# A change to a kernel

A Trainium2 kernel in raw Bass. Each change is traced through the code before it is run; then its result is given, and at the end why.

## The inputs

From the reference program:

~~~python
kernel_name = 'mk_gnn_resnorm_d2_gnn_r32_619fd0'
~~~

The reference program's inputs, by name, type and shape:

~~~text
x: float32 [3125, 128]
src: int32 [100000]
dst: int32 [100000]
edge_weight: float32 [100000]
L0_gnn_Wm: float32 [257, 128]
L0_gnn_bm: float32 [128]
L0_gnn_W1: float32 [256, 128]
L0_gnn_b1: float32 [128]
L0_gnn_W2: float32 [128, 128]
L0_gnn_b2: float32 [128]
L1_gnn_W1l: float32 [256, 128]
L1_gnn_b1l: float32 [256]
L1_gnn_W1r: float32 [256, 128]
L1_gnn_W2l: float32 [128, 256]
L1_gnn_b2l: float32 [128]
L1_gnn_W2r: float32 [128, 256]
~~~

## The kernel

This version passes the check below. Parts that the changes do not touch are left out, as marked.

~~~python
import concourse.bass as bass
from concourse import mybir
from contextlib import ExitStack
P = 128
N = 3125
F = 128
HID2 = 256
E = 100000
NT = -(-N // P)
LASTN = N - (NT - 1) * P
SB = 256
NS = -(-E // SB)
LASTE = E - (NS - 1) * SB
NG = -(-NS // 2)
BB = -(-NS // P)
BLAST = NS - (BB - 1) * P
EW = 2 * NG * SB
W = 13
COLS = NT * W
AW = N + W
AWORDS = NT * AW // 2
HR = 4
GR = 4
MR = 2
WR = 2
RC = 16
XG = 4
NX = -(-NT // XG)
NODST = 4095
BIG = 1.7e38
EPS = 1e-5
SLACK = 32
NBL = -(-N // 512)
LATE = NT - 3
ORDER = (5, 0, 1, 2, 3, 4, 6)
STARTS = "a superbatch's first destination node, which is below N"
def size(t):
    return LASTN if t == NT - 1 else P
# ... lines 39 to 45 stand in the diff
        s = 32 * p + 38
        for q in range(p):
            made.append((s, p, 4 * q, 4 * q + 4, True))
            s += 3
        s = max(s, 32 * p + 49)
        for j in range(p + 1):
            made.append((s, j, 4 * p, 4 * p + 4, j == 0))
            s += 2
    for j in range(5):
# ... lines 55 to 61 stand in the diff
    return len(supers(g)) * SB
def gnn_kernel(nc, x, src, dst, w, Wm, bm, W1, b1, W2, b2, W1lT, b1l, W1rT, W2lT, b2l, W2rT, out):
    f32, i32, bf16, f16 = mybir.dt.float32, mybir.dt.int32, mybir.dt.bfloat16, mybir.dt.float16
    ALU, ACT = mybir.AluOpType, mybir.ActivationFunctionType
    def dram(name, shape, dt=f32):
        return nc.dram_tensor(name, shape, dt, kind="Internal").ap()
    zs_d = dram("zs_d", [NT * P, F])
    x1_d = dram("x1_d", [NT * P, F])
    r_d = dram("r_d", [NT * P, F])
    g_d = dram("g_d", [NT * P, F])
    parts_d = dram("parts_d", [NT * P, 3 * F], bf16)
    zr_d = dram("zr_d", [2 * P, NT * P])
    scale_d = dram("scale_d", [1, NT * P])
    mask_d = dram("mask_d", [1, EW + SB], bf16)
    wp_d = dram("wp_d", [3, EW], bf16)
    ww_d = dram("ww_d", [3, F], bf16)
    run_d = dram("run_d", [EW, F])
    ctx = ExitStack()
    with ctx:
        def sb(name, shape, dt=f32):
            return ctx.enter_context(nc.sbuf_tensor(name, shape, dt))
        def sem(name):
            return ctx.enter_context(nc.semaphore(name))
        def carve(base, *shapes):
            at, views = 0, []
            for dt, *dims in shapes:
# ... lines 88 to 105 left out
            assert at <= base.shape[1], (at, base.shape)
            return views
        ident = sb("ident", [P, P])
        ones_b = sb("ones_b", [P, P], bf16)
        one_r = sb("one_r", [1, 1])
        eps = sb("eps", [P, 1])
        scale_c = sb("scale_c", [P, NT])
        large = sb("large", [P, 1], i32)
        cols = sb("cols", [P, 5])
        b2_c = sb("b2_c", [P, F])
        ww9 = sb("ww9", [P, F], bf16)
        w1a, w1b, wc, w2 = (sb(n, [P, F]) for n in ("w1a", "w1b", "wc", "w2"))
        w1r = sb("w1r", [P, HID2])
        st = sb("st", [P, 2, 6])
        mv = sb("mv", [P, 2, 2])
        sd = sb("sd", [P, 2])
        rs = sb("rs", [P, 2])
        bm_c, b1_c, c0_c, b1l_c = cols[:, 0:1], cols[:, 1:2], cols[:, 2:3], cols[:, 3:5]
        adj_w = sb("adj_w", [P, AWORDS])
        adj = adj_w[:, :].bitcast(bf16).rearrange("p (h n) -> p h n", n=AW)
        (xin, xT, zs_s, dst_i, src_i, w_s, dst_f, src_f, hi_i, hi_f, lo_f, rel, key_f, ends_f, key3_f, key2_f, res,
         wp_s, mask_s, io_i, num_i, num_f, dn_i, dn_f, bad, over, ws, wd, wdT, ww_row, ww_res, ww_p, none_s) = carve(
            adj_w,
            (f32, NT, F), (f32, NT * P), (f32, NT, F),
            (i32, BB, SB), (i32, BB, SB), (f32, BB, SB), (f32, BB, SB), (f32, BB, SB), (i32, BB, SB), (f32, BB, SB),
            (f32, BB, SB), (f32, BB, SB), (f32, BB, SB), (f32, BB, SB), (f32, BB, SB), (f32, BB, P), (f32, BB, SB),
# ... lines 132 to 138 stand in the diff
            area,
            (f32, AW), (f32, F), (f32, P), (bf16, P), (f32, P), (f32, P), (bf16, 3, F), (f32, 2, P), (f32, P), (bf16, WR, 512),
# ... lines 141 to 147 stand in the diff
        (_, x1g, gres, b2b, _, w1l, w2_0, gparts, late, w2_1, scT, zrT, hB) = carve(
            area,
            (f32, AW), (f32, 2, 2, F), (f32, 2, F), (f32, F), (f32, 384 - F), (f32, HID2), (f32, HID2),
            (bf16, NT, 3 * F), (bf16, NT - 20, 3 * F), (f32, HID2), (f32, 512), (f32, 2, 512), (f32, 2, 2, 512))
        w2lr = (w2_0, w2_1)
        def part(h):
            return gparts[:, h, :] if h < 20 else late[:, h - 20, :]
        xr_last = gparts[:, NT - 1, :].bitcast(f32)[:, 0:F]
        def x_rows(t):
            return xr_last if t == NT - 1 else xr
        hT_last = gparts[:, NT - 2, :].bitcast(f32)[:, 0:F]
        def hid(t):
            return hT_last if t == NT - 1 else hT
        rx, yv, yo = carve(area, (f32, 3, F), (f32, 3, F), (f32, 3, F))
        (q_idx, q_mask, q_wp, q_on, q_rows, q_S, q_carry, q_out, node_i, node, q_dst_i, q_dst, q_junk, q_acc, q_cnt, q_has, q_scl,
         q_end, q_e, q_x, q_xT, q_a, q_aT, q_h, q_y, q_o, q_r, q_wd, q_w1l, q_w2l, q_w2r, q_bm, q_b2l, q_one) = carve(
            adj_w,
            (i32, 2), (bf16, SB), (bf16, SB), (f32, SB), (f32, 2, F), (f32, SB), (f32, 1), (f32, 2, P), (i32, NT), (f32, NT),
            (i32, SB), (f32, SB), (f32, 2 * NT, SB), (f32, 2, NT), (f32, 2, NT), (f32, NT), (f32, NT),
            (i32, NT), (f32, F), (f32, F), (f32, P), (f32, F), (f32, P), (f32, 2, P), (f32, F), (f32, F), (f32, F),
            (f32, F), (f32, HID2), (f32, 2, F), (f32, 2, F), (f32, F), (f32, F), (f32, P))
        bank = [ctx.enter_context(nc.psum_tensor(f"bank{i}", [P, 512], f32)) for i in range(8)]
        T_BANK, S_BANK, L_BANK, A_BANK, M0, M1 = bank[0:2], bank[2], bank[3], bank[4:6], bank[6], bank[7]
        clean, consts, order = sem("clean"), sem("consts"), sem("order")
        l_x = [sem(f"l_x{i}") for i in range(4)]
        l_src, l_dst, l_w, l_next, l_starts, l_ws, l_par, l_ww = (
# ... lines 174 to 184 left out
        l_mask = [sem(f"l_mask{i}") for i in range(MR)]
        l_wp = [sem(f"l_wp{i}") for i in range(WR)]
        l_quad, piece_ps, acc_sb = sem("l_quad"), sem("piece_ps"), sem("acc_sb")
        t_ps, scanned, sT_ps, st_sb = sem("t_ps"), sem("scanned"), sem("sT_ps"), sem("st_sb")
        made, picked, ae_ps, ae_sb = sem("made"), sem("picked"), sem("ae_ps"), sem("ae_sb")
        l_xr, xr_sb, deg_ps, scale_sb, scale_st = (
            sem(n) for n in ("l_xr", "xr_sb", "deg_ps", "scale_sb", "scale_st"))
        v_ps, hid_sb, o_ps, y_sb, var_sb, sd_sb = (sem(n) for n in ("v_ps", "hid_sb", "o_ps", "y_sb", "var_sb", "sd_sb"))
# ... lines 193 to 203 left out
        q_begin, q_noded, q_noted, q_in = sem("q_begin"), sem("q_noded"), sem("q_noted"), [sem(f"q_in{q}") for q in range(3)]
        q_counted, q_tile = sem("q_counted"), [sem(f"q_tile{q}") for q in range(3)]
        q_got = [sem(f"q_got{q}") for q in range(3)]
        q_ends = [sem(f"q_ends{q}") for q in range(3)]
        q_pe, q_act, q_dve = sem("q_pe"), sem("q_act"), sem("q_dve")
        block = ctx.enter_context(nc.Block())
        IN, LANDED = 96, 32
        PE_RUN, ACT_RUN, DVE_RUN = 2 * NS, NS, 3 * NS + 1
        PE_TILE, ACT_TILE, DVE_TILE = (5, 3, 0), (4, 2, 1), (7, 2, 5)
        DVE_COUNT = 3 * NS + 5
        def pe_at(q):
            return q * PE_RUN + NT * sum(PE_TILE[:q])
        def act_at(q):
            return q * ACT_RUN + NT * sum(ACT_TILE[:q])
        def dve_at(q):
            return 1 + q * DVE_RUN + NT * sum(DVE_TILE[:q]) + (DVE_COUNT if q else 0)
        def by_shape(eng, usual, general):
            eng.wait_ge(large_ready, 1)
            is_large = eng.value_load(large[0:1, 0:1], min_val=0, max_val=P)
            with eng.If(is_large):
                general()
            with eng.Else():
                usual()
        def tiled(table, t, m):
            return table[t * P:(t + m) * P, :].rearrange("(t p) f -> p t f", p=P)
        def slots(k, off):
# ... lines 230 to 236 stand in the diff
        def pieces(k, off=0):
            return [(c, *p) for c, p in enumerate(PIECES) if p[0] + off == k]
        def width(j):
            return min(512, N - 512 * j)
        @block.sync
        def _(sp):
            for i in range(3):
                sp.dma_start(xin[:, 8 * i:8 * i + 8, :], tiled(x, 8 * i, 8)).then_inc(l_x[i], 16)
            sp.dma_start(xin[0:LASTN, NT - 1, :], x[(NT - 1) * P:N, :]).then_inc(l_x[3], 16)
            sp.dma_start(ws[:, :], Wm[F:2 * F, :]).then_inc(l_ws, 16)
            sp.dma_start(ww_row[0:1, :], Wm[2 * F:2 * F + 1, :]).then_inc(l_ww, 16)
            for tile, table in ((wd[:, :], Wm[0:F, :]), (w1a[:, :], W1[0:F, :]), (w1b[:, :], W1[F:2 * F, :]), (w2[:, :], W2),
                                (w1r[:, :], W1rT), (bm_c, bm.rearrange("(p o) -> p o", o=1)),
                                (b1_c, b1.rearrange("(p o) -> p o", o=1)), (b1l_c[:, 0:1], b1l[0:P].rearrange("(p o) -> p o", o=1)),
                                (b1l_c[:, 1:2], b1l[P:HID2].rearrange("(p o) -> p o", o=1)),
                                (b2_c[:, :], b2.rearrange("(o f) -> o f", o=1).broadcast_to([P, F]))):
                sp.dma_start(tile, table).then_inc(l_par, 16)
            sp.wait_ge(ww_ready, 1)
            sp.dma_start(ww_d.rearrange("a f -> (a f)").rearrange("(o n) -> o n", o=1),
                         ww_p[0:1, :, :].rearrange("p a f -> p (a f)")).then_inc(ww_stored, 16)
            def store_rows(j):
                t, m = XG * j, min(XG, NT - XG * j)
                sp.wait_ge(zs_sb, j + 1)
                if size(t) == P:
                    sp.dma_start(tiled(zs_d, t, m), zs_s[:, t:t + m, :]).then_inc(zs_st, 16)
                else:
# ... lines 263 to 292 left out
            def usual():
                def load_edges(g):
                    n, i = edges(g), g % MR
                    if g >= MR:
                        sp.wait_ge(scanned, g - MR + 1)
                    sp.dma_start(mask[:, i, 0:n], mask_d[0:1, 512 * g:512 * g + n].broadcast_to([P, n])).then_inc(l_mask[i], 16)
# ... lines 299 to 325 left out
                for k in range(NG + 5):
                    if k < NG:
# ... lines 328 to 340 left out
                sp.wait_ge(picked, NG)
                sp.wait_ge(t_ps, NG)
# ... lines 343 to 345 left out
                sp.wait_ge(ae_ps, NS)
# ... lines 347 to 477 left out
        def _(act):
# ... lines 479 to 495 left out
            nc.scalar.copy(src_f[:, :, :], src_i[:, :, :]).then_inc(src_f_ready, 1)
            act.wait_ge(l_dst, 48)
            nc.scalar.copy(dst_f[:, :, :], dst_i[:, :, :]).then_inc(dst_f_ready, 1)
            def copy_xT(j):
                a, b = 512 * j, min(512 * j + 512, N)
                act.wait_ge(x_T, j + 1)
                nc.scalar.copy(xT[:, a:b], bank[2 + j % 2][:, 0:b - a]).then_inc(x_sb, 1)
# ... lines 503 to 505 left out
            nc.scalar.copy(wp_s[:, 0, :, :], w_s[:, :, :]).then_inc(w_high, 1)
# ... lines 507 to 509 left out
            nc.scalar.copy(wp_s[:, 1, :, :], res[:, :, :]).then_inc(w_mid, 1)
            for j in range(4, NX):
                copy_xT(j)
            for n, (u, tile) in enumerate(((0, lo_n), (1, lo_n), (0, key_n), (1, key_n), (0, key3_n), (1, key3_n))):
                act.wait_ge(nat_T, n + 1)
                nc.scalar.copy(tile[:, u, 0:NS], bank[(6, 7, 0, 1)[n % 4]][:, 0:NS]).then_inc(nat_sb, 1)
            act.wait_ge(nat_T, 7)
            nc.scalar.copy(key2_n[:, 0:NS], bank[0][:, 0:NS]).then_inc(nat_sb, 1)
            act.wait_ge(wd_T, 1)
            nc.scalar.copy(wdT[:, :], bank[5][:, 0:P]).then_inc(wd_sb, 1)
            act.wait_ge(l_starts, 32)
            act.wait_ge(zs_st, 16 * NX)
            act.wait_ge(wp_st, 16 * 3 * BB)
            act.wait_ge(mask_st, 16 * (BB + 1))
            act.wait_ge(large_ready, 1)
            act.wait_ge(wc_sb, 1)
            def usual():
                starts = []
                def adjacent(g):
                    for s in supers(g):
                        if s % RC == 0:
                            starts[:] = nc.values_load_multi_w_load_instructions(
                                d0_r[:, s:min(s + RC, NS)], engines=[mybir.EngineType.Activation], min_val=0, max_val=N - 1,
                                skip_runtime_bounds_check_because=STARTS)[1]
                        at = starts[s % RC]
                        act.wait_ge(ae_ps, s + 1)
                        if s:
                            act.wait_ge(ae_sb, s)
                        nc.scalar.copy(adj[:, :, bass.ds(at, W)], A_BANK[s % 2][:, 0:COLS].rearrange("p (h w) -> p h w", w=W))
                        nc.scalar.copy(aggT[:, bass.ds(at, W)], A_BANK[s % 2][:, 384:384 + W]).then_inc(ae_sb, 1)
# ... lines 540 to 548 stand in the diff
                def root(t):
                    act.wait_ge(var_sb, t + 1)
                    nc.scalar.activation(sd[0:size(t), 0:1], mv[0:size(t), 0, 1:2], ACT.Sqrt, bias=eps[0:size(t), :]).then_inc(sd_sb, 1)
                def copy_x1T(t):
                    act.wait_ge(x1_T, t + 1)
                    if t:
                        act.wait_ge(zr_st, 16 * t)
                    nc.scalar.copy(zr[:, 0, 0:size(t)], M0[:, 384:384 + size(t)]).then_inc(x1T_sb, 1)
                def copy_zr(t):
                    act.wait_ge(zr_ps, t + 1)
                    for a in range(2):
                        last = nc.scalar.activation(zr[:, a, 0:size(t)], M1[:, (2 + a) * P:(2 + a) * P + size(t)], ACT.Identity, bias=b1l_c[:, a:a + 1])
# ... lines 561 to 569 stand in the diff
                        copy_x1T(t)
                    for t in tiles(k, 9):
                        root(t)
                    for t in tiles(k, 4):
                        copy_xr(t)
                def relu(i):
                    j = ORDER[i]
                    act.wait_ge(h1_pre, i + 1)
                    nc.scalar.activation(hB[:, i % 2, :, 0:width(j)], hB[:, i % 2, :, 0:width(j)], ACT.Relu).then_inc(h1_sb, 1)
                def of_pair(n, i):
                    t, m = PAIRS[n]
                    return gparts[0:size(t), t:t + m, i * F:(i + 1) * F]
                def split(n):
                    t, m = PAIRS[n]
                    k = size(t)
                    act.wait_ge(gr_ps, n + 1)
                    nc.scalar.copy(of_pair(n, 0), bank[5 + n % 3][0:k, 0:m * HID2].rearrange("p (t f) -> p t f", f=HID2)[:, :, 0:F]).then_inc(g_high, 1)
                    act.wait_ge(g_rest, n + 1)
                    nc.scalar.copy(of_pair(n, 1), gres[0:k, 0:m, :]).then_inc(g_mid, 1)
                for j in range(NBL + 1):
                    if j < NBL:
                        relu(j)
                    for n in pairs_of(j - 1):
                        split(n)
                for t in range(NT):
                    act.wait_ge(z_var, t + 1)
                    nc.scalar.activation(sd[0:size(t), t % 2:t % 2 + 1], mv[0:size(t), t % 2, 1:2], ACT.Sqrt,
                                         bias=eps[0:size(t), :]).then_inc(z_sd, 1)
            def general():
                def run(q, i):
                    act.wait_ge(q_pe, i * 2 + (pe_at(q) + 2))
                    nc.scalar.copy(q_out[:, :, :], bank[1][:, 0:SB].rearrange("p (u f) -> p u f", f=F)).then_inc(q_act, 1)
# ... lines 602 to 609 left out
                for t in range(NT):
                    k, at = size(t), pe_at(0) + PE_RUN + 5 * t
                    act.wait_ge(q_pe, at + 1)
                    nc.scalar.copy(q_xT[:, 0:k], bank[0][:, 0:k]).then_inc(q_act, 1)
                    act.wait_ge(q_pe, at + 3)
                    nc.scalar.copy(q_aT[:, 0:k], bank[2][:, 0:k]).then_inc(q_act, 1)
# ... lines 616 to 620 left out
                for t in range(NT):
                    k, at = size(t), pe_at(1) + PE_RUN + 3 * t
                    act.wait_ge(q_pe, at + 1)
                    nc.scalar.copy(q_xT[:, 0:k], bank[0][:, 0:k])
                    nc.scalar.copy(q_aT[:, 0:k], bank[2][:, 0:k]).then_inc(q_act, 1)
# ... lines 626 to 636 left out
        def _(pool):
# ... lines 638 to 640 left out
            nc.gpsimd.affine_select(out=ident[:, :], in_=ident[:, :], compare_op=ALU.not_equal, fill=1.0, base=0,
# ... lines 642 to 653 left out
            def usual():
                for g in range(GR, NG):
# ... lines 656 to 688 left out
        def _(dve):
# ... lines 690 to 698 left out
            nc.vector.memset(ident[:, :], 0.0).then_inc(clean, 1)
# ... lines 700 to 709 left out
            nc.vector.tensor_copy(i_rel[:, 0:W], io_i[:, 1:W + 1])
# ... lines 711 to 734 left out
            nc.vector.scalar_tensor_tensor(key_f[:, :, :], hi_f[:, :, :], float(W), rel[:, :, :], ALU.mult, ALU.add).then_inc(rows_ready[1], 1)
# ... lines 736 to 760 left out
            link(nc.vector.tensor_scalar(bad[:, 0, :], bad[:, 0, :], float(W - 1), None, ALU.is_gt))
            nc.vector.tensor_reduce(over[:, 0:1], bad[:, :, 0:BB - 1], mybir.AxisListType.XY, ALU.add)
            link(nc.vector.tensor_reduce(over[0:BLAST, 1:2], bad[0:BLAST, :, BB - 1:BB], mybir.AxisListType.XY, ALU.add))
            link(nc.vector.tensor_reduce(over[:, 3:4], over[:, 0:3], mybir.AxisListType.X, ALU.add))
            nc.vector.tensor_scalar(over[:, 3:4], over[:, 3:4], 1.0, None, ALU.min).then_inc(bad_ready, 1)
            dve.wait_ge(bad_ps, 1)
            nc.vector.tensor_copy(large[0:1, 0:1], bank[4][0:1, 0:1]).then_inc(large_ready, 1)
            dve.wait_ge(wc_ps, 1)
            nc.vector.tensor_copy(c0_c, bank[5][:, 256:257])
            nc.vector.tensor_copy(wc[:, :], bank[5][:, P:2 * P]).then_inc(wc_sb, 1)
            dve.wait_ge(nat_sb, 7)
            def usual():
                def one_hots(g):
                    for s in supers(g):
                        if s >= HR:
                            dve.wait_ge(ae_ps, s - HR + 2)
                        r = s % HR
                        for u in range(2):
                            nc.vector.tensor_scalar(hot_l[:, r, u, :], i_key[:, 0:P], lo_n[:, u, s:s + 1], None, ALU.is_equal)
                            nc.vector.tensor_scalar(hot_d[:, r, u, :], i_key[:, 0:COLS], key_n[:, u, s:s + 1], None, ALU.is_equal)
                        nc.vector.tensor_tensor(hot_x[:, r, 0:NT], i_hi[:, 0:NT], key2_n[:, s:s + 1].broadcast_to([P, NT]),
                                                ALU.is_equal).then_inc(made, 1)
                def pick(g):
                    if g >= 2:
                        dve.wait_ge(ae_ps, 2 * (g - 1))
                    lasts = key3_n[:, :, 2 * g:2 * g + 2].unsqueeze(3).broadcast_to([P, 2, 2, W])
                    near = i_rel[:, 0:W].unsqueeze(1).unsqueeze(1).broadcast_to([P, 2, 2, W])
                    nc.vector.tensor_tensor(sel[:, g % 2, :, :, :], near, lasts, ALU.is_equal).then_inc(picked, 1)
                def scan(g):
# ... lines 790 to 801 stand in the diff
                    dve.wait_ge(piece_ps, c + 1)
                    if c:
                        dve.wait_ge(acc_sb, c)
                    if first:
                        nc.vector.tensor_copy(acc, made_by[:, 0:n]).then_inc(acc_sb, 1)
                    else:
                        nc.vector.tensor_tensor(acc, made_by[:, 0:n], acc, ALU.add).then_inc(acc_sb, 1)
                def degrees(t):
                    k = size(t)
                    dve.wait_ge(xr_sb, t + 1)
                    if t:
                        dve.wait_ge(scale_st, 16 * t)
                    nc.vector.tensor_scalar(hasB[:, 0:k], M1[:, 0:k], 1.0, None, ALU.min)
                    link(nc.vector.tensor_scalar(scB[:, 0:k], M1[:, 0:k], 1.0, None, ALU.max))
                    nc.vector.reciprocal(scB[:, 0:k], scB[:, 0:k]).then_inc(scale_sb, 1)
                def hidden(t):
                    k = size(t)
                    dve.wait_ge(v_ps, t + 1)
                    if 0 < t < NT - 1:
                        dve.wait_ge(x1_st, 32 * t)
                    if t:
                        dve.wait_ge(x1_T, t)
                    h = tmp[:, 0:k]
                    link(nc.vector.scalar_tensor_tensor(h, M0[:, 0:k], c0_c, hasB[:, 0:k], ALU.add, ALU.mult))
                    link(nc.vector.tensor_tensor(h, h, M0[:, P:P + k], ALU.add))
                    nc.vector.tensor_scalar(hid(t)[:, 0:k], h, b1_c, 0.0, ALU.add, ALU.max).then_inc(hid_sb, 1)
                def stats(t):
                    k = size(t)
                    y = tmp[0:k, :]
                    dve.wait_ge(o_ps, t + 1)
                    nc.vector.tensor_copy(scale_c[0:k, t:t + 1], M0[0:k, 0:1])
                    nc.vector.tensor_tensor(y, M0[0:k, 2 * P:2 * P + F], x_rows(t)[0:k, :], ALU.add).then_inc(y_sb, 1)
                    dve.wait_ge(y_sb, t + 1)
                    link(nc.vector.tensor_tensor(y, y, b2_c[0:k, :], ALU.add))
                    link(nc.vector.bn_stats(st[0:k, 0, :], y))
                    nc.vector.bn_aggr(mv[0:k, 0, :], st[0:k, 0, :]).then_inc(var_sb, 1)
                def normed(t):
                    k = size(t)
                    dve.wait_ge(sd_sb, t + 1)
                    link(nc.vector.reciprocal(rs[0:k, 0:1], sd[0:k, 0:1]))
                    nc.vector.tensor_scalar(hid(t)[0:k, :], tmp[0:k, :], mv[0:k, 0, 0:1], rs[0:k, 0:1], ALU.subtract, ALU.mult).then_inc(x1_sb, 1)
                def three_parts(t):
                    k = size(t)
                    p, rest = (pt[0:k] if t < NT - 2 else part(t)[0:k, :].rearrange("p (a f) -> p a f", f=F)), tmp[0:k, :]
                    if t >= NT - 2:
                        dve.wait_ge(ae_ps, NS)
                    dve.wait_ge(x1_sb, t + 1)
                    link(nc.vector.tensor_copy(p[:, 0, :], hid(t)[0:k, :]))
                    link(nc.vector.tensor_tensor(rest, hid(t)[0:k, :], p[:, 0, :], ALU.subtract))
                    link(nc.vector.tensor_copy(p[:, 1, :], rest))
                    nc.vector.tensor_tensor(p[:, 2, :], rest, p[:, 1, :], ALU.subtract).then_inc(parts_sb, 1)
                for k in range(SLOTS):
                    if k < NG:
                        scan(k)
# ... lines 856 to 864 stand in the diff
                        normed(t)
                    for t in tiles(k, 8):
                        stats(t)
                    for t in tiles(k, 6):
# ... lines 869 to 877 stand in the diff
                    n = width(j)
                    dve.wait_ge(l1_ps, i + 1)
                    dve.wait_ge(l_sc, 16 * (i + 1))
                    dve.wait_ge(acc_sb, len(PIECES) + 2)
                    m = aggT[:, 512 * j:512 * j + n]
                    link(nc.vector.tensor_tensor(m, bank[i % 3][:, 0:n], m, ALU.add))
                    nc.vector.tensor_tensor(m, m, scT[:, 0:n], ALU.mult).then_inc(mean_sb, 1)
                def joined(i):
                    n = width(ORDER[i])
                    dve.wait_ge(h1_ps, i + 1)
                    dve.wait_ge(l_zr, 16 * (i + 1))
                    if i >= 2:
                        dve.wait_ge(gr_ps, pairs_of(i - 2)[-1] + 1)
                    dve.wait_ge(zr_ps, NT)
                    for a in range(2):
                        last = nc.vector.tensor_tensor(hB[:, i % 2, a, 0:n], bank[3 + a][:, 0:n], zrT[:, a, 0:n], ALU.add)
                    last.then_inc(h1_pre, 1)
                def split(n):
                    t, m = PAIRS[n]
                    k = size(t)
                    b = bank[5 + n % 3][0:k, 0:m * HID2].rearrange("p (t f) -> p t f", f=HID2)
                    a = x1g[0:k, n % 2, 0:m, :]
                    dve.wait_ge(l_x1[n % 2], 16 * (n // 2 + 1))
                    dve.wait_ge(g_high, n + 1)
                    if n:
                        dve.wait_ge(g_sb, n)
# ... lines 904 to 1043 left out
        def _(pe):
            pe.wait_ge(consts, 2)
            pe.wait_ge(src_f_ready, 1)
            for u in range(2):
                for c in range(BB):
                    last = nc.tensor.transpose(bank[u][:, c * P:(c + 1) * P], src_f[:, c, u * P:(u + 1) * P], ident[:, :])
            last.then_inc(src_T, 1)
            def x_transposed(j):
                if j >= 2:
                    pe.wait_ge(x_sb, j - 1)
                for t in range(XG * j, min(XG * j + XG, NT)):
                    k, o = size(t), t % XG * P
                    pe.wait_ge(l_x[t // 8], 16)
                    last = nc.tensor.transpose(bank[2 + j % 2][:, o:o + k], xin[0:k, t, :], ident[0:k, 0:k])
# ... lines 1058 to 1066 left out
            def natural(n, rows, u):
# ... lines 1068 to 1072 left out
                for c in range(BB):
                    last = nc.tensor.transpose(b[:, c * P:(c + 1) * P], rows[:, c, u * P:(u + 1) * P], ident[:, :])
# ... lines 1075 to 1093 left out
            pe.wait_ge(bad_ready, 1)
            nc.tensor.matmul(bank[4][0:1, 0:1], over[:, 3:4], over[:, 4:5], start=True, stop=True).then_inc(bad_ps, 1)
            pe.wait_ge(l_par, 16 * 10)
            nc.tensor.transpose(bank[5][:, 0:P], wd[:, :], ident[:, :]).then_inc(wd_T, 1)
            pe.wait_ge(wd_sb, 1)
            nc.tensor.matmul(bank[5][:, P:2 * P], wdT[:, :], w1b[:, :], start=True, stop=True)
            nc.tensor.matmul(bank[5][:, 2 * P:2 * P + 1], w1b[:, :], bm_c, start=True, stop=True).then_inc(wc_ps, 1)
            pe.wait_ge(nat_sb, 7)
            pe.wait_ge(wc_sb, 1)
            pe.wait_ge(large_ready, 1)
            pe.wait_ge(l_ww, 64)
            def usual():
                def rows_T(g):
                    n, o = edges(g), T_BANK[g % 2]
                    pe.wait_ge(l_wp[g % WR], 48 * (g // WR + 1))
                    if g >= 2:
                        pe.wait_ge(scanned, g - 1)
                    nc.tensor.matmul(o[:, 0:n], ww9[0:9, :], wp9[:, g % WR, 0:n], start=True, stop=False)
                    pe.wait_ge(landed[g % GR], 64 * (g // GR) + 16 * (n // P))
                    for b in range(n // P):
                        last = nc.tensor.matmul(o[:, b * P:(b + 1) * P], gring[:, g % GR * 4 + b, :], ident[:, :],
                                                start=False, stop=b == n // P - 1, is_transpose=True)
                    last.then_inc(t_ps, 1)
                def products(g):
                    n = edges(g)
                    pe.wait_ge(scanned, g + 1)
# ... lines 1120 to 1126 stand in the diff
                    pe.wait_ge(picked, g + 1)
                    for s in supers(g):
                        o, r, q = A_BANK[s % 2], s % HR, (s - 1) % HR
                        pe.wait_ge(made, s + 1)
                        if s >= 2:
# ... lines 1132 to 1138 stand in the diff
                                                    stop=u == 1 and s == 0)
                        if s:
                            last = nc.tensor.matmul(o[:, 0:COLS].rearrange("p (h w) -> p h w", w=W)[:, :, 0], hot_l[:, q, 1, :],
                                                    hot_x[:, q, 0:NT], start=False, stop=True)
                        last.then_inc(ae_ps, 1)
                def degrees(t):
                    k, c = size(t), t * P
                    pe.wait_ge(l_xr, 16 * (t + 1))
                    pe.wait_ge(ae_sb, supers(last_group(t))[-1] + 1)
                    if t:
                        pe.wait_ge(y_sb, t)
                    if t >= 2:
                        pe.wait_ge(zr_sb, t - 1)
                    for h in range(NT):
                        nc.tensor.matmul(M1[:, 0:k], ones_b[:, :], adj[:, h, c:c + k], start=h == 0, stop=h == NT - 1)
                    nc.tensor.transpose(M1[:, P:P + k], x_rows(t)[0:k, :], ident[0:k, 0:k]).then_inc(deg_ps, 1)
                def values(t):
                    k = size(t)
                    pe.wait_ge(xr_sb, t + 1)
                    nc.tensor.matmul(M0[:, 0:k], wc[:, :], xTt[:, 0:k], start=True, stop=True)
                    nc.tensor.matmul(M0[:, P:P + k], w1a[:, :], xTt[:, 0:k], start=True, stop=False)
                    nc.tensor.matmul(M0[:, P:P + k], w1b[:, :], aggT[:, t * P:t * P + k], start=False, stop=True).then_inc(v_ps, 1)
                def outputs(t):
                    k = size(t)
                    pe.wait_ge(hid_sb, t + 1)
                    nc.tensor.matmul(M0[0:k, 2 * P:2 * P + F], hid(t)[:, 0:k], w2[:, :], start=True, stop=True)
                    nc.tensor.matmul(M0[0:k, 0:1], scB[0:1, 0:k], one_r[0:1, 0:1], start=True, stop=True).then_inc(o_ps, 1)
                def x1_transposed(t):
                    k = size(t)
                    pe.wait_ge(x1_sb, t + 1)
                    nc.tensor.transpose(M0[:, 384:384 + k], hid(t)[0:k, :], ident[0:k, 0:k]).then_inc(x1_T, 1)
# ... lines 1170 to 1182 left out
                def half_piece(c, j, h0, h1, at, load):
                    if at == h0:
                        pe.wait_ge(l_quad, 16 * len([p for p in PIECES[:c + 1] if p[4]]))
                        pe.wait_ge(ae_sb, supers(last_group(4 * j + 3))[-1] + 1)
                        if c:
                            pe.wait_ge(acc_sb, c)
                    for h in (at, at + 1):
                        last = products_of(L_BANK, j, h, quad[:, h - h0, :], h == h0, h == h1 - 1)
                    if at + 2 == h1:
                        last.then_inc(piece_ps, 1)
                def drain_piece(j, h0, h1):
                    for h in range(h0, h1):
                        last = products_of(bank[0] if j == 5 else L_BANK, j, h, part(h), h == 0, h == LATE - 1)
                    if h1 == LATE:
                        last.then_inc(piece_ps, 1)
                def layer1(i, h0, h1):
                    if i >= 3:
                        pe.wait_ge(mean_sb, i - 2)
                    pe.wait_ge(parts_sb, h1)
                    for h in range(h0, h1):
                        last = products_of(bank[i % 3], ORDER[i], h, part(h), h == LATE, h == NT - 1)
                    if h1 == NT:
                        last.then_inc(l1_ps, 1)
                for k in range(SLOTS):
                    for c, _, j, h0, h1, load in pieces(k, 1):
                        if h1 - h0 == 4:
                            half_piece(c, j, h0, h1, h0 + 2, load)
                    for c, _, j, h0, h1, load in pieces(k):
                        half_piece(c, j, h0, h1, h0, load)
# ... lines 1212 to 1220 stand in the diff
                        x1_transposed(t)
                    for t in tiles(k, 7):
                        outputs(t)
                    for t in tiles(k, 5):
                        values(t)
                    for t in tiles(k, 3):
                        degrees(t)
                    for i, (at, j, h0, h1) in enumerate(DRAIN):
                        if at == k:
                            if i == 0:
                                pe.wait_ge(ae_sb, NS)
                            if i < 3:
                                pe.wait_ge(l_parts[i], 32 if i == 2 else 16)
                            if i == 3:
                                pe.wait_ge(acc_sb, len(PIECES))
                            drain_piece(j, h0, h1)
                            if i == 3:
                                pe.wait_ge(acc_sb, len(PIECES) + 1)
                                for n in range(3):
                                    layer1(n, LATE, NT - 1)
                for n in range(3):
                    layer1(n, NT - 1, NT)
                def hidden(i):
                    n = width(ORDER[i])
                    pe.wait_ge(l_tail, 80)
                    pe.wait_ge(mean_sb, i + 1)
# ... lines 1247 to 1265 left out
                for j in range(NBL + 1):
# ... lines 1267 to 1270 left out
                    if j + 3 < NBL:
                        layer1(j + 3, LATE, NT)
# ... lines 1273 to 1285 left out
            def general():
                def run(q, i):
# ... lines 1288 to 1290 left out
                    for u in range(2):
                        last = nc.tensor.matmul(bank[0][:, u * P:(u + 1) * P], q_rows[:, u, :], ident[:, :], start=q > 0, stop=q > 0 or u == 1)
                    last.then_inc(q_pe, 1)
                    pe.wait_ge(q_dve, i * 3 + (dve_at(q) + 1 + 2))
                    for u in range(2):
                        last = nc.tensor.transpose(bank[1][:, u * P:(u + 1) * P], q_S[:, u * P:(u + 1) * P], ident[:, :])
# ... lines 1297 to 1304 left out
                for t in range(NT):
                    k, at, act_now = size(t), dve_at(1) - NT * 7 + 7 * t, act_at(0) + ACT_RUN + 4 * t
                    pe.wait_ge(q_tile[0], 32 * t + 16)
                    nc.tensor.transpose(bank[0][:, 0:k], q_x[0:k, :], ident[0:k, 0:k]).then_inc(q_pe, 1)
# ... lines 1309 to 1312 left out
                    nc.tensor.transpose(bank[2][:, 0:k], q_a[0:k, :], ident[0:k, 0:k]).then_inc(q_pe, 1)
# ... lines 1314 to 1318 left out
                    nc.tensor.matmul(bank[4][0:k, 0:F], q_one[0:1, 0:k], b2_c[0:1, :], start=False, stop=True).then_inc(q_pe, 1)
                runs(1)
                for t in range(NT):
                    k, at, act_now = size(t), dve_at(2) - NT * 2 + 2 * t, act_at(1) + ACT_RUN + 2 * t
                    pe.wait_ge(q_dve, at + 1)
                    nc.tensor.transpose(bank[0][:, 0:k], q_x[0:k, :], ident[0:k, 0:k])
                    nc.tensor.transpose(bank[2][:, 0:k], q_a[0:k, :], ident[0:k, 0:k]).then_inc(q_pe, 1)
                    pe.wait_ge(q_act, act_now + 1)
                    for a in range(2):
                        o = bank[3][:, a * P:a * P + k]
                        nc.tensor.matmul(o, q_w1l[:, a * P:(a + 1) * P], q_aT[:, 0:k], start=True, stop=False)
                        last = nc.tensor.matmul(o, w1r[:, a * P:(a + 1) * P], q_xT[:, 0:k], start=False, stop=True)
                    last.then_inc(q_pe, 1)
                    pe.wait_ge(q_act, act_now + 2)
                    for o, wt in ((bank[4][0:k, 0:F], q_w2l), (bank[4][0:k, F:2 * F], q_w2r)):
                        for a in range(2):
                            last = nc.tensor.matmul(o, q_h[:, a, 0:k], wt[:, a, :], start=a == 0, stop=a == 1 and wt is q_w2l)
                    last = nc.tensor.matmul(bank[4][0:k, F:2 * F], q_one[0:1, 0:k], q_b2l[0:1, :], start=False, stop=True)
                    last.then_inc(q_pe, 1)
                runs(2)
            by_shape(pe, usual, general)
_INS = ["x", "src", "dst", "edge_weight", "L0_gnn_Wm", "L0_gnn_bm", "L0_gnn_W1", "L0_gnn_b1", "L0_gnn_W2", "L0_gnn_b2",
        "L1_gnn_W1l", "L1_gnn_b1l", "L1_gnn_W1r", "L1_gnn_W2l", "L1_gnn_b2l", "L1_gnn_W2r"]
_TRANSPOSED = ["L1_gnn_W1l", "L1_gnn_W1r", "L1_gnn_W2l", "L1_gnn_W2r"]
def kernel(**inputs):
    import numpy as np
# ... lines 1345 to 1351 stand in the diff
        a = np.ascontiguousarray(a.T if name in _TRANSPOSED else a)
        arrays[f"in_{name}_dram"] = a
        args.append(nc.dram_tensor(f"in_{name}_dram", a.shape, _mybir.dt.from_np(a.dtype), kind="ExternalInput").ap())
    args.append(nc.dram_tensor("out_0_dram", (N, F), _mybir.dt.float32, kind="ExternalOutput").ap())
    gnn_kernel(nc, *args)
    r = run(nc, [arrays], core_ids=[0])
    return r.results[0]["out_0_dram"]
~~~

## The check

Each version is built for the chip and then run in the instruction-level simulator with its race detector on. The run must end, and the outputs must be finite and agree with the reference within bounds. A version can fail by a data race, a semaphore race, a deadlock, NaN or inf, wrong values, a read of memory that it has not written, or a refusal by the build. The simulator fills memory that was never written with NaN and refuses most reads of bytes that still belong to an earlier tile.

## Change 1, to the kernel above

~~~diff
--- before.py
+++ after.py
@@ -39,7 +39,7 @@
 def last_group(t):
     return min(NG - 1, 8 * t + 9)
 def turn(t):
-    return NG + 5 if t == NT - 1 else last_group(t)
+    return NG + 6 if t == NT - 1 else last_group(t) + 1
 def plan():
     made = []
     for p in range(5):
@@ -55,7 +55,7 @@
         made.append((NG - 3 + j, j, 20, LATE, j == 0))
     return made
 PIECES = plan()
-DRAIN = ((NG + 4, 5, 0, 8), (NG + 8, 5, 8, 16), (NG + 10, 5, 16, LATE), (NG + 12, 6, 0, LATE))
+DRAIN = ((NG + 5, 5, 0, 8), (NG + 9, 5, 8, 16), (NG + 11, 5, 16, LATE), (NG + 13, 6, 0, LATE))
 def supers(g):
     return range(2 * g, min(2 * g + 2, NS))
 def edges(g):
@@ -132,7 +132,7 @@
             (bf16, 3, BB, SB), (bf16, BB, SB),
             (i32, 512), (i32, BB), (f32, BB), (i32, BB), (f32, BB), (f32, 4, BB), (f32, 5), (f32, F), (f32, F), (f32, F),
             (f32, F), (f32, F), (bf16, 3, F), (bf16, 2))
-        AREA = 14752
+        AREA = 15776
         area = sb("area", [P, AREA])
         (aggT, xr, xTt, hasB, tmp, hT, pt, zr, scB, edge,
          src_n, lo_n, key_n, key3_n, key2_n, gring, hot_l, hot_d, hot_x, S, St, mask, sel, i_key, i_hi, i_rel, quad) = carve(
@@ -141,7 +141,7 @@
             (i32, 2, NS), (f32, 2, NS), (f32, 2, NS), (bf16, 2, 2 * NG), (bf16, NS + 1),
             (f32, GR * 4, F),
             (bf16, HR, 2, P), (bf16, HR, 2, COLS), (bf16, HR, NT + 1),
-            (f32, 2, 512), (f32, 512), (bf16, MR, 512), (f32, 2, 2, 2, W),
+            (f32, 3, 512), (f32, 2, 512), (bf16, MR, 512), (f32, 2, 2, 2, W),
             (f16, COLS + 1), (bf16, NT + 1), (bf16, W + 1), (bf16, 4, 3 * F))
         wp9 = edge[0:9]
         d0_r = edge[64:65].bitcast(i32).rearrange("p a b -> p (a b)")
@@ -230,7 +230,7 @@
             return k - off if 0 <= k - off < NG else None
         def tiles(k, off):
             return [t for t in range(NT) if turn(t) + off == k]
-        SLOTS = NG + 5 + 17
+        SLOTS = NG + 6 + 17
         PAIRS = [(t, min(2, NT - t)) for j in ORDER for t in range(4 * j, min(4 * j + 4, NT), 2)]
         def pairs_of(i):
             return [n for n, (t, m) in enumerate(PAIRS) if i >= 0 and t // 4 == ORDER[i]]
@@ -540,9 +540,9 @@
                 def messages(g):
                     n = edges(g)
                     act.wait_ge(sT_ps, g + 1)
-                    if g:
-                        act.wait_ge(ae_ps, 2 * g)
-                    nc.scalar.copy(St[:, 0:n], S_BANK[:, 0:n]).then_inc(st_sb, 1)
+                    if g >= 2:
+                        act.wait_ge(ae_ps, 2 * (g - 1))
+                    nc.scalar.copy(St[:, g % 2, 0:n], S_BANK[:, 0:n]).then_inc(st_sb, 1)
                 def copy_xr(t):
                     act.wait_ge(deg_ps, t + 1)
                     nc.scalar.copy(xTt[:, 0:size(t)], M1[:, P:P + size(t)]).then_inc(xr_sb, 1)
@@ -561,9 +561,9 @@
                     last.then_inc(zr_sb, 1)
                 for k in range(SLOTS):
                     if slots(k, 2) is not None:
-                        adjacent(k - 2)
-                    if slots(k, 1) is not None:
-                        messages(k - 1)
+                        messages(k - 2)
+                    if slots(k, 3) is not None:
+                        adjacent(k - 3)
                     for t in tiles(k, 15):
                         copy_zr(t)
                     for t in tiles(k, 12):
@@ -790,12 +790,12 @@
                     n = edges(g)
                     dve.wait_ge(t_ps, g + 1)
                     dve.wait_ge(l_mask[g % MR], 16 * (g // MR + 1))
-                    if g >= 2:
-                        dve.wait_ge(sT_ps, g - 1)
+                    if g >= 3:
+                        dve.wait_ge(sT_ps, g - 2)
                     if g:
                         dve.wait_ge(scanned, g)
-                    nc.vector.tensor_tensor_scan(S[:, g % 2, 0:n], mask[:, g % MR, 0:n], T_BANK[g % 2][:, 0:n],
-                                                 S[:, (g + 1) % 2, 511:512] if g else 0.0, ALU.min, ALU.max).then_inc(scanned, 1)
+                    nc.vector.tensor_tensor_scan(S[:, g % 3, 0:n], mask[:, g % MR, 0:n], T_BANK[g % 2][:, 0:n],
+                                                 S[:, (g + 2) % 3, 511:512] if g else 0.0, ALU.min, ALU.max).then_inc(scanned, 1)
                 def add_piece(c, j, first):
                     n = width(j)
                     acc, made_by = aggT[:, 512 * j:512 * j + n], (bank[0] if j == 5 else L_BANK)
@@ -856,9 +856,9 @@
                     for c, s, j, h0, h1, _ in pieces(k, 1) + pieces(k):
                         if s + (h1 - h0) // 2 - 1 == k:
                             add_piece(c, j, h0 == 0)
-                    if slots(k, 1) is not None:
-                        one_hots(k - 1)
-                        pick(k - 1)
+                    if slots(k, 2) is not None:
+                        one_hots(k - 2)
+                        pick(k - 2)
                     for t in tiles(k, 11):
                         three_parts(t)
                     for t in tiles(k, 10):
@@ -869,9 +869,9 @@
                         hidden(t)
                     for t in tiles(k, 5):
                         degrees(t)
-                    if k == NG + 11:
+                    if k == NG + 12:
                         add_piece(len(PIECES), 5, True)
-                    if k == NG + 16:
+                    if k == NG + 17:
                         add_piece(len(PIECES) + 1, 6, True)
                 def mean(i):
                     j = ORDER[i]
@@ -1120,7 +1120,7 @@
                     if g:
                         pe.wait_ge(st_sb, g)
                     for b in range(n // P):
-                        last = nc.tensor.transpose(S_BANK[:, b * P:(b + 1) * P], S[:, g % 2, b * P:(b + 1) * P], ident[:, :])
+                        last = nc.tensor.transpose(S_BANK[:, b * P:(b + 1) * P], S[:, g % 3, b * P:(b + 1) * P], ident[:, :])
                     last.then_inc(sT_ps, 1)
                 def adjacent(g):
                     pe.wait_ge(st_sb, g + 1)
@@ -1132,7 +1132,7 @@
                             pe.wait_ge(ae_sb, s - 1)
                         for u in range(2):
                             b = s % 2 * 2 + u
-                            nc.tensor.matmul(o[:, 384:384 + W], St[:, b * P:(b + 1) * P], sel[:, g % 2, u, s % 2, :],
+                            nc.tensor.matmul(o[:, 384:384 + W], St[:, g % 2, b * P:(b + 1) * P], sel[:, g % 2, u, s % 2, :],
                                              start=u == 0, stop=u == 1)
                         for u in range(2):
                             last = nc.tensor.matmul(o[:, 0:COLS], hot_l[:, r, u, :], hot_d[:, r, u, :], start=u == 0,
@@ -1212,9 +1212,9 @@
                     if k < NG:
                         rows_T(k)
                     if slots(k, 2) is not None:
-                        adjacent(k - 2)
-                    if slots(k, 1) is not None:
-                        products(k - 1)
+                        products(k - 2)
+                    if slots(k, 3) is not None:
+                        adjacent(k - 3)
                     for t in tiles(k, 14):
                         roots(t)
                     for t in tiles(k, 11):
@@ -1345,7 +1345,7 @@
     import concourse.bacc as bacc
     from concourse import mybir as _mybir
     from concourse.bass_utils import run_bass_kernel_spmd as run
-    nc = bacc.Bacc("TRN2", target_bir_lowering=False, num_devices=1, dynamic_dma_scratch_size=8192)
+    nc = bacc.Bacc("TRN2", target_bir_lowering=False, num_devices=1, dynamic_dma_scratch_size=4096)
     arrays, args = {}, []
     for name in _INS:
         a = np.asarray(inputs[name])
~~~

### Trace

**Step 1. The hunks in order.**
1. `turn(t)`: `last_group(t)` becomes `last_group(t) + 1`; the last tile goes from NG+5 to NG+6. Every tile stage moves.
2. `DRAIN`: all four slots move one later; touches `bank[0]`, `L_BANK`.
3. `AREA` 14752 to 15776 words.
4. `S` grows to (3, 512) and `St` to (2, 512); later views of `area` move.
5. `SLOTS` grows by one.
6. ACT `messages`: `St[:, g % 2, ...]`, wait on `ae_ps`.
7. ACT loop: `messages(k - 2)`, then `adjacent(k - 3)`.
8. DVE `scan`: `S[:, g % 3]`, carry from `(g + 2) % 3`, wait `sT_ps >= g - 2`.
9. DVE loop: `one_hots` and `pick` at k-2.
10. DVE: extra `add_piece` calls at NG+12 and NG+17.
11. PE `products` reads `S[:, g % 3]`.
12. PE `adjacent` reads `St[:, g % 2]`.
13. PE loop: `products(k - 2)`, `adjacent(k - 3)`.
14. DMA scratch 8192 to 4096.

The rest of `plan()`, with the slots of `PIECES`, is unchanged.

**Step 2. Space.** `AREA` gains 1024 words, 4096 bytes per partition. `adj_w` is 25·3138/2 = 39225 words = 156900 bytes; `area` is 63104; the small tensors add 4820 (512+256+4+4+100+4+20+512+256+2048+1024+48+16+8+8). The sum is 224824. The Trainium skill's SBUF page gives 224 KiB = 229376 bytes less the descriptor scratch; with 4096 taken, about 225,100 remain, with little to spare. The growth equals the scratch given up, so space is level with the earlier version. Whether 4096 bytes of ring suffice for every Pool DMA rests partly on left-out lines; no printed line shows an overflow.

**Step 3. Do the moved views collide with the second carve of `area`?** First carve, new words: `hot_d` 10296–11596, `hot_x` to 11648, `S` to 13184, `St` to 14208, `mask` to 14720, `quad` 15007–15775. Second carve: `gparts` 4802–9602, `late` to 10562, `w2_1` to 10818, `scT` to 11330, `zrT` to 12354, `hB` to 14402. `gparts` and `late` end before `S`, so their overlaps do not change. `zrT` overlaps `S`, as it did. `hB` overlaps `S`, `St` and some `mask`; it is written by `joined`, which waits `h1_ps` and `zr_ps >= NT`, behind all edge work on PE. No new collision there; the `zrT` load's wait is in left-out lines.

**Step 4. Three `S` slots.** For g=3, `scan` writes slot 0, read last by `products(0)`; the wait `sT_ps >= 1` covers it. For g=100 it writes slot 1, read by `products(97)`; the wait is 98, which covers it. The carry for g=100 is slot 102 % 3 = 0 = 99 % 3, and `scanned >= 100` precedes it. For g=195 the slot is 0, the carry 197 % 3 = 2 = 194 % 3. These hold.

**Step 5. Two `St` slots.** `messages(g)` overwrites slot g % 2, last read by `adjacent(g-2)`. The wait `ae_ps >= 2*(g-1)` counts superbatches of groups 0 to g-2. For g=2 it is 2, for g=195 it is 388. PE reads the same index behind `st_sb >= g+1`.

**Step 6. Does the deeper pipeline deadlock?** At slot k PE does `rows_T(k)`, `products(k-2)`, `adjacent(k-3)`. ACT `messages(k-2)` needs `sT_ps` from the same slot's `products`, which precedes `adjacent(k-3)` on PE. `adjacent(k-3)` needs `st_sb >= k-2`, from ACT's previous slot, and `picked >= k-2`, from DVE's previous slot. DVE `one_hots(k-2)` with s=2(k-2)+1 waits `ae_ps >= s-2`, the first superbatch of `adjacent(k-3)`, whose hot rows were made a slot earlier. No cycle appears.

**Step 7. Tile stages against the pieces.** Tile stages moved by one slot; the pieces did not: `s = 32 * p + 38`, each `(s, p, 4 * q, 4 * q + 4, True)`. A four-row piece runs its first half in slot s and its second in s+1, and raises `piece_ps` when `at + 2 == h1`.

First, is the adjacency there in time? For p=1 the piece is at slot 70 and waits on group `last_group(7)` = 65, whose `adjacent` is now at slot 68. That closes.

Next: `add_piece` with `first` does `nc.vector.tensor_copy(acc, made_by[:, 0:n])`, where `acc` is `aggT[:, 512 * j:512 * j + n]`. Layer 0 reads those same columns in `values`: `nc.tensor.matmul(M0[:, P:P + k], w1b[:, :], aggT[:, t * P:t * P + k], ...)`. What puts the read before the overwrite?

Take p=1, j=1: columns 512–1023, tiles 4 to 7. Tile 7 reads columns 896–1023. `values` runs at `tiles(k, 5)`.
- Before: turn(7) = 65, so `values(7)` is in slot 70. The piece's second half, in slot 71, follows it on PE. The TensorE page states that MATMULs start and complete in program order, so `piece_ps` implied that `values(7)` was done.
- After: turn(7) = 66, so `values(7)` is in slot 71. The PE slot body begins with `for c, _, j, h0, h1, load in pieces(k, 1)`, which runs the second half and raises `piece_ps`. Then come `rows_T(71)`, `products(69)`, `adjacent(68)`, and only later `values(7)`.

**Step 8. Does another wait order them?** DVE in slot 71 runs `scan(71)`, then `add_piece` (70 + 2 - 1 = 71), which waits `piece_ps >= c + 1` and `acc_sb >= c`. Neither counts `values(7)`. `scan(71)` needs `t_ps >= 72`, raised by `rows_T(71)`, also ahead of `values(7)`. The wait on `v_ps` for tile 7 is in `hidden(7)`, at DVE slot 72, after the overwrite.

In the other direction, `values(7)` waits only `xr_sb >= 8`, raised by ACT. PE's earlier waits in slot 71, `scanned >= 70`, `picked >= 69` and `made`, are met by DVE work before this `add_piece`. PE's next wait on `acc_sb` is in the next piece, slot 81. So the DVE write of columns 512–1023 and the PE read of 896–1023 are unordered both ways.

**Step 9. Other trips.** For p=4 the first piece is at slot 166 with its second half at 167; turn(19) = 162, so `values(19)` is at 167, the same overlap. Likewise for p=2 and p=3. For p=0 the first piece is at slot 49 and `values(3)` at 39, so no overlap there.

**Step 10. The tail.** `DRAIN` at NG+11 precedes the DVE add at NG+12, and NG+13 precedes NG+17; the spacing matches the last tile's turn of NG+6. The printed SP loop still ends at `range(NG + 5)`; what follows is left out, so nothing is concluded from it.

**Step 11. Weighing.** The buffer rings and space hold. The fault is the unshifted `PIECES` slots: layer 1's first partial sum overwrites `aggT` columns that layer 0's `values` of tile 4p+3 has yet to read, with no semaphore between. It arises on every schedule from p=1, so the race detector should report it. Wrong values in those tiles would be a likely consequence, but the race is met first. The forecast is a data race on `aggT`.

Verdict before the run: it fails with a data race (chance of passing: 4 in 100).

### Result

The version failed with a data race.

~~~text
RaceCondition: Single-core race (core 0)
READ(area) without proper synchronization with prior op WRITE(area) which is DVE instruction #1009, but this READ is only synchronized with DVE instructions through #1007.
Prior Instruction I-15147 : DVE TensorCopy wait:S[acc_sb]>=1 out=[dt.float32@area_set+512:[[15776, 128], [1, 512]]] in=[dt.float32@bank3_set:[[512, 128], [1, 512]]]  update:S[acc_sb]++1
Current Instruction I-22251 :  PE Matmult out=[dt.float32@bank6_set+128:[[512, 128], [1, 128]]] in=[dt.float32@area_set+896:[[15776, 128], [1, 128]], dt.float32@w1b_set:[[128, 128], [1, 128]]] start_tensor_calc=False stop_tensor_calc=True tile_size=(128, 128) tile_position=(0, 0)  update:S[v_ps]++1
~~~

## Trying a fix

Step 7 found this: the prior write at `area_set+512` from `bank3_set` is `add_piece` for p=1, j=1, and the Matmult reading `area_set+896` is `values(7)`. The PIECES slots must move one later, as the tile stages and DRAIN did.

~~~diff
--- before.py
+++ after.py
@@ -44,14 +44,14 @@
     made = []
     for p in range(5):
-        s = 32 * p + 38
+        s = 32 * p + 39
         for q in range(p):
             made.append((s, p, 4 * q, 4 * q + 4, True))
             s += 3
-        s = max(s, 32 * p + 49)
+        s = max(s, 32 * p + 50)
         for j in range(p + 1):
             made.append((s, j, 4 * p, 4 * p + 4, j == 0))
             s += 2
     for j in range(5):
-        made.append((NG - 3 + j, j, 20, LATE, j == 0))
+        made.append((NG - 2 + j, j, 20, LATE, j == 0))
     return made
 PIECES = plan()
~~~

For p=1 the second half now runs at slot 72, after `values(7)` at 71; for p=4 it is 168 after 167. PE order then puts `piece_ps` behind the read. The last piece is at slot 198, before DRAIN at 201, and piece spacing is unchanged. The left-out SP loads and the `range(NG + 5)` tail remain the main risk, with the smaller DMA scratch second. A pass is likely. Chance of passing: 83 in 100.

The patched version passed the check.

The run confirms that the race is gone; the patched version was not run on a chip. The patch cures the fault and keeps the deeper pipeline, giving up one slot of lead for the pieces. "must move" is too wide: the pieces at `NG - 2 + j` stood at slots 193 to 197 before the patch, after the last `values` read of their columns, `values(19)` at slot 167, so issue order on PE already covered them. No run tested `32 * p + 50` alone.

## Why change 1 failed

Engines are ordered only by semaphores; the Trainium skill's architecture page calls unsynced access to the same memory a real hazard, so a chip could read layer 1's partial sum in place of layer 0's. Before the change the protection was issue order on PE: the read was issued ahead of the matmuls that raise `piece_ps`. Since MATMULs complete in program order (step 7), that signal also meant that the read was done.

The trace in hindsight. Steps 7 and 8 decided it, and both hold: the signal comes ahead of the read in one PE slot, and the wait on `v_ps` in `hidden` comes a slot too late for DVE. Step 9's other trips agree on a recount: p = 2 and p = 3 meet at slots 103 and 135.

Step 2's doubt about the 4096-byte ring, step 3's about the `zrT` load and step 10's about the tail rested on left-out lines. The patched version leaves those lines alone and passes, so the check finds no fault there; for the ring on a chip that is not run. No second fault showed.

To carry over. When pipeline stages move by a slot, check every schedule kept in a separate table such as `plan()` against the moved stages. Where a semaphore protects an earlier read only because the signalling matmul is issued after it on PE, check that this issue order survives.
